# A change to a kernel

A Trainium2 kernel in raw Bass. Each change is traced through the code before it is run; then its result is given, and at the end why.

## The inputs

The reference program's inputs, by name, type and shape:

~~~text
L0_attn_x: float32 [8, 512, 128]
L0_attn_proj_mat: float32 [8, 128]
L0_attn_Wq: float32 [128, 128]
L0_attn_bq: float32 [128]
L0_attn_Wk: float32 [128, 128]
L0_attn_bk: float32 [128]
L0_attn_Wv: float32 [128, 128]
L0_attn_bv: float32 [128]
L0_attn_Wo: float32 [128, 128]
L0_attn_bo: float32 [128]
L0_ffn_W1: float32 [8, 128, 512]
L0_ffn_b1: float32 [8, 512]
L0_ffn_W2: float32 [8, 512, 128]
L0_ffn_b2: float32 [8, 128]
L0_ffn_Wr: float32 [128, 8]
L0_ffn_br: float32 [8]
~~~

## The kernel

This version passes the check below. Parts that the changes do not touch are left out, as marked.

~~~python
import math
from contextlib import ExitStack
import concourse.bass as bass
from concourse import mybir
F32 = mybir.dt.float32
U32 = mybir.dt.uint32
BF16 = mybir.dt.bfloat16
F16 = mybir.dt.float16
ALU = mybir.AluOpType
ACT = mybir.ActivationFunctionType
AX = mybir.AxisListType
P = 128
BATCH, LEN = 8, 512
LT = LEN // P
TILES = BATCH * LT
HEADS, DH = 16, 8
HG = 4
G = HEADS // HG
PADH = P // G
FEAT = 128
SPL = 3
PADW = PADH + DH
STK = SPL * SPL * DH
EXP, HID, HT = 8, 512, 4
UNITS = 16
UC = 1024
# ... lines 27 to 33 stand in the diff
TURN = 1.0 / (2.0 * math.pi * math.sqrt(DH))
MAGIC = 12582912.0
TWO_PI = 6.2831850051879883
EPS = 1e-5
KV_SCALE = 1.0 / FEAT
MAGIC_LAST = 0.5 - 1.0 / 256
TOPK = 2
ROWS = BATCH * LEN
REGION = ROWS + P
XW = P + 2
N_TILES = 72
UNROLL = 8
Y_RING = 4
RING_X = UNROLL
AT_W2, AT_B2, AT_B1 = HID, 2 * HID, 2 * HID + P
WROW = AT_B1 + HT
EARLY = HG * G * LEN // 2 // WROW
# ... lines 51 to 55 left out
def build(nc, x, proj, Wq, bq, Wk, bk, Wv, bv, Wo, bo, W1, b1, W2, b2, Wr, br,
          c_ident, c_negi, c_mask, c_iota, c_base, c_tile, c_tri, c_tok, c_pad, out):
    parts_dram = nc.dram_tensor("parts_dram", [BATCH, 2, SPL, P, LEN], BF16).ap()
# ... lines 59 to 63 left out
    with ctx:
        def sb(name, shape, dt=F32):
            return ctx.enter_context(nc.sbuf_tensor(name, shape, dt))
        def sem(name):
            return ctx.enter_context(nc.semaphore(name))
        ident = sb("ident", [P, P])
        negi = sb("negi", [P, P], F16)
        mask = sb("mask", [STK, SPL])
        ident4 = sb("ident4", [P, P])
        minus_2 = sb("minus_2", [P, P])
        minus_half = sb("minus_half", [P, 2])
        w_raw = sb("w_raw", [P, 4, P])
        wo_perm = sb("wo_perm", [P, P])
        wT = sb("wT", [P, 3, P])
        woT = sb("woT", [P, P])
        bqk = sb("bqk", [2, P])
        bqk_p = sb("bqk_p", [2, P])
        bqk_t = sb("bqk_t", [P, 2])
        bv_raw = sb("bv_raw", [P, P])
        bv_bc = sb("bv_bc", [P, LT, P])
        bo_bc = sb("bo_bc", [P, LT, P])
        pr = sb("pr", [STK, 3, FEAT])
        prb = sb("prb", [STK, 3, FEAT], BF16)
        proj_stk = sb("proj_stk", [STK, FEAT], BF16)
# ... lines 88 to 97 left out
        ends_u = sb("ends_u", [P, EXP], U32)
        xr_T = sb("xr_T", [P, LEN])
        lg = sb("lg", [P, LT, EXP])
        top8 = sb("top8", [P, LT, EXP])
        idx8 = sb("idx8", [P, LT, EXP], U32)
        hot = sb("hot", [P, TOPK, LT, EXP])
        picks = sb("picks", [P, LT * EXP], F16)
        slot_m = sb("slot_m", [P, LT, EXP])
        slot_k = sb("slot_k", [P, TOPK, LT, EXP])
        slots = sb("slots", [P, TOPK, LT], U32)
        best = sb("best", [P, TILES, TOPK])
        b1_raw = sb("b1_raw", [EXP * HT, P])
        b1_s = sb("b1_s", [P, EXP * HT])
        b2_s = sb("b2_s", [EXP, P])
# ... lines 112 to 117 stand in the diff
        qk_f = sb("qk_f", [P, 2, LEN])
        parts = sb("parts", [P, 2, SPL, LEN], BF16)
        weights_mem = sb("weights_mem", [P, EXP * WROW])
        stk = weights_mem[0:STK, 0:HG * G * LEN].bitcast(BF16).rearrange("p (s a g n) -> p s a g n", s=2, a=HG, g=G)
        v_pad = sb("v_pad", [P, LT, G, HG * PADW])
        turns = sb("turns", [P, 2, UC], F16)
        feats = sb("feats", [P, HALF, 2, UC])
        kvT = sb("kvT", [P, 2, FEAT])
        c_sum = sb("c_sum", [P, 1])
        kv_c = sb("kv_c", [P, P])
        kv_pad = sb("kv_pad", [P, 2, G, HG * PADW])
        outT = sb("outT", [P, LEN])
        y = sb("y", [P, LT, P])
        stats = sb("stats", [P, LT, 6])
# ... lines 132 to 149 left out
        tab_f = take(6 * N_TILES).rearrange("p (k i) -> p k i", k=6)
        tab_row = take(N_TILES).bitcast(U32)
        tab_e = take(N_TILES).bitcast(U32)
        gate = take(4 * TILES).rearrange("p (k t) -> p k t", k=4)
        y_back = take(Y_RING * TOPK * LEN).rearrange("p (r k t d) -> p r k t d", r=Y_RING, k=TOPK, t=LT)
        y_sum = take(2 * LEN).rearrange("p (r t d) -> p r t d", r=2, t=LT)
        stats_f = take(2 * LT * 6).rearrange("p (r t n) -> p r t n", r=2, t=LT)
        mv_f = take(2 * LT * 2).rearrange("p (r t n) -> p r t n", r=2, t=LT)
        rstd_f = take(2 * LT).rearrange("p (r t) -> p r t", r=2)
        shift_f = take(2 * LT).rearrange("p (r t) -> p r t", r=2)
        y_fin = take(2 * LEN).rearrange("p (r t d) -> p r t d", r=2, t=LT)
        ang = ctx.enter_context(nc.psum_tensor("ang", [P, 3, UC], F32))
        misc = ctx.enter_context(nc.psum_tensor("misc", [P, 2, 512], F32))
        banks = [ang[:, i // 2, (i % 2) * 512:(i % 2) * 512 + 512] for i in range(6)] + \
# ... lines 164 to 170 stand in the diff
            "lg_mm", "lg_ok", "top_ok", "idx_ok", "hot_ok", "picked", "rk_mm", "slot_ok", "slotk_ok", "slots_ok", "meta", "based",
            "xr_mm", "xr_ev", "x_kept", "scattered", "rt", "b1_mm", "b1_ok", "b2_mm", "b2_ok", "tab_ok", "pads_in",
            "gap_ok", "gap_exp", "gates_ok", "xT_t", "xT_e", "h_t", "h_e", "w_ok", "pads_at", "y_t", "y_e",
            "pick1", "pick2", "y_at_ok", "first_ok", "sum1", "sum2", "fin_stat", "fin_aggr", "fin_eps", "fin_rstd", "fin_mean", "fin_shift", "fin_ok", "wload", "xload", "v_zero", "held",
        )}
        stk_in = [[sem(f"stk_in{side}{g}") for g in range(HG)] for side in range(2)]
        w2_in = [sem(f"w2_in{part}") for part in range(2)]
        x_in_sem = [sem(f"x_tile_in{r}") for r in range(RING_X)]
        y_sem = [sem(f"y_sent{r}") for r in range(UNROLL)]
        fin_sem = [sem(f"stored{r}") for r in range(2)]
        y_in_sem = [sem(f"y_in{r}") for r in range(Y_RING)]
        block = ctx.enter_context(nc.Block())
        def wait(eng, name, per, b, off):
            sm = s[name] if isinstance(name, str) else name
            if isinstance(b, int):
                if per * b + off > 0:
                    eng.wait_ge(sm, per * b + off)
            else:
                eng.wait_ge(sm, b * per + off)
        def hold(eng, name, per, b, off):
            wait(eng, name, per, b, off)
            if not isinstance(b, int):
                eng.sem_inc(s["held"], 1)
        def back(i, r, n):
            return (i, r - n) if r >= n else (i - 1, r - n + UNROLL)
        def dense(pads):
            return pads.rearrange("p n (a w) -> p n a w", a=HG)[:, :, :, 0:DH]
        def gate_of(k, n, t):
            return gate[:, 2 + k, n * LT + t:n * LT + t + 1]
        def tile_steps(eng, steps):
            last = N_TILES // UNROLL
            steps(0, True, False)
            with eng.Fori(1, last - 1) as i:
                steps(i, False, False)
            steps(last - 1, False, False)
            steps(last, False, True)
        def entries(engine, table, i, most):
            cols = table[0:1, i * UNROLL:(i + 1) * UNROLL] if isinstance(i, int) \
                else table[0:1, bass.ds(i * UNROLL, UNROLL)]
            return nc.values_load_multi_w_load_instructions(cols, engines=[engine], min_val=0, max_val=most)[1]
        def sequences(eng, body):
            body(0, 0)
            with eng.Fori(0, (BATCH - 2) // RING) as i:
# ... lines 214 to 234 stand in the diff
                    dst = parts_dram[b, side].rearrange("i r n -> r i n")
                    sp.dma_start(dst, parts[:, side, :, :]).then_inc(s["parts_out"], 16)
                    hold(sp, "parts_out", 32, b, 16 * side + 16)
                def read(side, hg):
                    hold(sp, "angles", UNITS, b, HALF * side + 2 * hg + 2 - UNITS)
                    rows = parts_dram[b, side].rearrange("i (d h) n -> (i d) (h n)", d=DH)
                    src = rows[:, hg * G * LEN:(hg + 1) * G * LEN]
                    sp.dma_start(stk[:, side, hg, :, :].rearrange("p g n -> p (g n)"),
                                 src.unsqueeze(0).broadcast_to([SPL, SPL * DH, G * LEN]))\
                        .then_inc(stk_in[side][hg], 16)
                for side in range(2):
                    write(side)
                    for hg in range(HG):
                        read(side, hg)
            def load_x(b):
                hold(sp, "xT_mm", 1, b, 0)
                sp.dma_start(x_in[:, :, :], x_rows[b]).then_inc(s["xin_in"], 16)
            load_x(1)
            stack(0)
            for t in range(BATCH):
                sp.dma_start(x_all[:, t * LT:(t + 1) * LT, :], x_rows[t]).then_inc(s["xload"], 16)
            sp.dma_start(wr_s[:, :], Wr).then_inc(s["wload"], 16)
            sp.dma_start(br_bc[:, :], br.partition_broadcast(P)).then_inc(s["wload"], 16)
            for dst, src in ((iota[:, :], c_iota.partition_broadcast(P)), (base[:, :], c_base.partition_broadcast(P)),
                             (base_0[:, :], c_base.partition_broadcast(P)), (tile_no[:, :], c_tile.partition_broadcast(P)),
                             (tri[:, :], c_tri), (pad_rows[:, :], c_pad)):
                sp.dma_start(dst, src).then_inc(s["wload"], 16)
            sp.dma_start(rows_s[:, :, P:XW], c_tok).then_inc(s["wload"], 16)
            sp.dma_start(b1_raw[:, :], b1.rearrange("e (j p) -> (e j) p", p=P)).then_inc(s["wload"], 16)
            sp.dma_start(b2_s[:, :], b2).then_inc(s["wload"], 16)
            with sp.Fori(1, BATCH - 1) as b:
# ... lines 266 to 268 left out
            sp.dma_start(routed_dram[EXP * REGION:EXP * REGION + P, :], pad_rows[:, :]).then_inc(s["pads_in"], 16)
            for part, (lo, hi) in enumerate(((0, EARLY), (EARLY, EXP))):
                sp.wait_ge(s["angles"], UNITS * (BATCH - 1) + HALF * (part + 1))
                for x_e in range(lo, hi):
                    sp.dma_start(experts[:, x_e, AT_W2:AT_B2].rearrange("p (j d) -> p j d", j=HT),
                                 W2[x_e].rearrange("(j p) d -> p j d", p=P)).then_inc(w2_in[part], 16)
                sp.dma_start(experts[:, lo:hi, 0:HID], W1[lo:hi].rearrange("e d h -> d e h")).then_inc(s["w1_in"], 16)
            sp.wait_ge(s["pads_at"], 1)
            ends = nc.values_load_multi_w_load_instructions(
                ends_u[0:1, :], engines=[mybir.EngineType.SP], min_val=0, max_val=EXP * REGION - P)[1]
            for end in ends:
                sp.dma_start(routed_dram[bass.ds(end, P), :], pad_rows[:, :]).then_inc(s["pads_in"], 16)
            sp.wait_ge(s["tab_ok"], 2)
            rows = entries(mybir.EngineType.SP, tab_row, 0, (EXP + 1) * REGION - P)
            sp.wait_ge(s["scattered"], 16 * TOPK * TILES)
            sp.wait_ge(s["pads_in"], 16 * (EXP + 1))
            def load_tile(i, r, q, row):
                if q >= 0:
                    hold(sp, "xT_t", UNROLL, i, r + 1 - RING_X)
                    hold(sp, "y_at_ok", UNROLL, i, r + 1 - RING_X)
                sp.dma_start(xg[:, r, :], routed_dram[bass.ds(row, P), :]).then_inc(x_in_sem[r], 16)
            for r in range(UNROLL):
                load_tile(0, r, -1, rows[r])
            with sp.Fori(1, N_TILES // UNROLL) as i:
# ... lines 293 to 295 left out
            for r in range(UNROLL):
                sp.wait_ge(y_sem[r], 16 * N_TILES // UNROLL)
            back = expert_dram[0:TOPK * ROWS, :].rearrange("(k b t p) d -> b k p t d", k=TOPK, t=LT, p=P)
            for n in range(BATCH + Y_RING):
                if n < BATCH:
                    if n >= Y_RING:
                        sp.wait_ge(s["sum2"], n - Y_RING + 1)
                    for k in range(TOPK):
                        sp.dma_start(y_back[:, n % Y_RING, k, :, :], back[n, k]).then_inc(y_in_sem[n % Y_RING], 16)
                if n >= Y_RING:
                    m = n - Y_RING
                    sp.wait_ge(s["fin_ok"], m + 1)
                    sp.dma_start(out_rows[m], y_fin[:, m % 2, :, :]).then_inc(fin_sem[m % 2], 16)
            for r in range(2):
                sp.wait_ge(fin_sem[r], 16 * BATCH // 2)
        @block.tensor
        def _(pe):
# ... lines 313 to 322 stand in the diff
                for t in range(LT):
                    mm = pe.transpose(misc[:, 0, t * P:(t + 1) * P], x_in[:, t, :], ident[:, :])
                mm.then_inc(s["xT_mm"], 1)
            def project(side, bank, b, *free):
                wait(pe, "xT_ev", 1, b, 1)
                wait(pe, *free)
                pe.matmul(misc[:, bank, :], wT[:, side, :], xT[:, :], start=True, stop=True)\
                    .then_inc(s["kq"[side] + "_mm"], 1)
            def v_product(b, bank, *free):
                wait(pe, *free)
                for t in range(LT):
# ... lines 334 to 343 stand in the diff
                    wait(pe, stk_in[side][hg], 16, b, 16)
                wait(pe, "sines", UNITS, b, u - RING + 1)
                a = ang[:, slot(ph, u), :]
                if side == 0:
                    for t in range(2):
                        for g in range(G):
                            at = (t * G + g) * FEAT
                            tok = (2 * half + t) * P
                            mm = pe.matmul(a[:, at:at + FEAT], stk[:, 0, hg, g, tok:tok + P], proj_stk[:, :],
                                           start=(g == 0), stop=False, skip_group_check=True)
                else:
                    for t in range(2):
                        mm = pe.matmul(a[:, t * 512:(t + 1) * 512], proj_stk[:, :],
                                       stk[:, 1, hg, 2 * half + t, :], start=True, stop=False,
                                       skip_group_check=True)
                mm.then_inc(s["angles"], 1)
            def reduce_turns(b, ph, u):
                wait(pe, "rounded", UNITS, b, u + 1)
                for t in range(2):
                    mm = pe.matmul(ang[:, slot(ph, u), t * 512:(t + 1) * 512], negi[:, :],
                                   turns[:, u % 2, t * 512:(t + 1) * 512], start=False, stop=True,
                                   skip_group_check=True)
                mm.then_inc(s["reduced"], 1)
# ... lines 367 to 369 left out
            def kv_product(b, u, *free):
                hg, half = u // 2, u % 2
                squared(b, u)
                if u == 0:
                    wait(pe, "v_ev", 1, b, 1)
                    wait(pe, *free)
                for t in range(2):
                    for g in range(G):
                        at = (t * G + g) * FEAT
                        mm = pe.matmul(misc[32 * g:32 * g + 32, 0, 0:2 * FEAT].rearrange("p (a m) -> p a m", a=2),
                                       v_pad[:, 2 * half + t, g, hg * PADH:(hg + 1) * PADH],
                                       feats[:, u, :, at:at + FEAT],
# ... lines 382 to 384 left out
            def kv_turn(b):
                wait(pe, "kvT_ev", 1, b, 1)
                o = misc[:, 0, :]
                pe.matmul(o[:, 0:P], kvT[:, 0, :], ident[:, :], start=True, stop=True, skip_group_check=True)
                pe.matmul(o[:, P:2 * P], kvT[:, 1, :], ident4[:, :], start=True, stop=False, skip_group_check=True)
# ... lines 390 to 393 left out
            def c_product(b):
                wait(pe, "kv_ev", 1, b, 1)
                pe.matmul(misc[:, 0, 2 * P:2 * P + 2], kv_c[:, :], minus_half[:, :], start=True, stop=True)\
                    .then_inc(s["c_mm"], 1)
            def out_product(b, hg, a, *free):
                u = HALF + 2 * hg
                if a == 0:
                    wait(pe, "sines", UNITS, b, u + 2)
# ... lines 402 to 406 left out
                for g in range(G):
                    mm = pe.matmul(misc[32 * g:32 * g + 32, 1, :], kv_pad[:, a, g, hg * PADH:(hg + 1) * PADH],
                                   feats[:, 2 * hg + g // 2, a, (g % 2) * LEN:(g % 2 + 1) * LEN],
                                   start=(hg == 0 and a == 0), stop=(hg == HG - 1 and a == 1),
# ... lines 411 to 413 left out
            def wo_product(b):
                wait(pe, "out_ev", 1, b, 1)
                for t in range(LT):
                    mm = pe.matmul(misc[:, 1, t * P:(t + 1) * P], outT[:, t * P:(t + 1) * P], woT[:, :],
                                   start=True, stop=True)
                mm.then_inc(s["wo_mm"], 1)
            def rows_T(b, *free):
                wait(pe, "xn_ok", 1, b, 1)
                wait(pe, *free)
                for t in range(LT):
                    mm = pe.transpose(misc[:, 1, t * P:(t + 1) * P], rows_s[:, t, 0:P], ident[:, :])
                mm.then_inc(s["xr_mm"], 1)
            def logits(b, *free):
                wait(pe, "xr_ev", 1, b, 1)
                wait(pe, *free)
                for t in range(LT):
                    mm = pe.matmul(misc[:, 1, t * EXP:(t + 1) * EXP], xr_T[:, t * P:(t + 1) * P], wr_s[:, :],
                                   start=True, stop=True)
                mm.then_inc(s["lg_mm"], 1)
            def ranks(b, *free):
                wait(pe, "picked", 1, b, 1)
                wait(pe, *free)
                o = misc[:, 1, :]
# ... lines 437 to 440 left out
                              start=False, stop=False, skip_group_check=True)
                for t in range(LT):
                    mm = pe.matmul(o[:, n:n + EXP], ones_b[:, :], picks[:, t * EXP:(t + 1) * EXP],
                                   start=False, stop=(t == LT - 1), skip_group_check=True)
                mm.then_inc(s["rk_mm"], 1)
            def body(b, ph):
                first = isinstance(b, int) and b == 0
                last = isinstance(b, int) and b == BATCH - 1
                for u in range(UNITS):
                    angles(b, ph, u)
                    if not (first and u == 0):
                        reduce_turns(b, ph, u - 1)
                    if u == 0 and not first:
                        out_product(b - 1, 2, 0)
# ... lines 455 to 461 stand in the diff
                        out_product(b - 1, 3, 1)
                    if u in KV_STEP:
                        kv_product(b, KV_STEP.index(u), *(("v_ev", 1, b, 1) if last else ("xT_ev", 1, b, 2)))
                    if u == 4 and not first:
                        wo_product(b - 1)
                    if u == 6 and not last:
                        project(0, 1, b + 1, *(("v_ev", 1, b, 1) if first else ("y_ok", 1, b, 0)))
                    if u == 7 and not last:
                        project(1, 1, b + 1, "k_ev", 1, b, 2)
                    if u == 8 and not first:
                        rows_T(b - 1, *(("y_ok", 1, b, 0) if last else ("q_ev", 1, b, 2)))
                    if u == 9 and not first:
                        logits(b - 1, "xr_ev", 1, b, 0)
                    if u == 12:
                        kv_turn(b)
                        if not first:
                            ranks(b - 1, "lg_ok", 1, b, 0)
                    if u == 13:
                        out_product(b, 0, 0, *(("q_ev", 1, b, 2) if first else ("based", 1, b, 0)))
# ... lines 481 to 488 left out
            pe.wait_ge(s["setup"], N_SETUP)
# ... lines 490 to 496 left out
            def expert_biases(lo, hi):
                if lo == 0:
                    pe.wait_ge(s["sines"], UNITS * BATCH)
                    pe.transpose(banks[5][:, 0:EXP * HT], b1_raw[:, :], ident[0:EXP * HT, 0:EXP * HT])\
                        .then_inc(s["b1_mm"], 1)
                    pe.wait_ge(s["b1_ok"], 1)
                for x_e in range(lo, hi):
# ... lines 504 to 507 left out
                    pe.matmul(o, ident[0:EXP, x_e:x_e + 1].broadcast_to([EXP, P]), b2_s[:, :],
                              start=True, stop=False)
                    for j in range(HT):
                        mm = pe.matmul(o, b1_s[:, x_e * HT + j:x_e * HT + j + 1].broadcast_to([P, P]),
# ... lines 512 to 520 left out
            def x_turn(i, r):
                wait(pe, x_in_sem[r % RING_X], 16, i, 16 * (r // RING_X) + 16)
                wait(pe, "xT_e", UNROLL, i, r - 1)
                pe.transpose(xT_bank[r % 2][:, 0:P], xg[:, r % RING_X, 0:P], ident[:, :]).then_inc(s["xT_t"], 1)
# ... lines 525 to 553 left out
        def _(act):
            def out_evac(b):
                wait(act, "out_mm", HG, b, HG)
                wait(act, "c_ev", 1, b, 1)
                wait(act, "wo_mm", 1, b, 0)
                act.activation(outT[:, :], misc[:, 1, :], ACT.Identity, bias=c_sum[:, :]).then_inc(s["out_ev"], 1)
            def proj_evac(b, side, bank):
                wait(act, "kq"[side] + "_mm", 1, b, 1)
                wait(act, "split", 6, b, 3 * side - 3)
                wait(act, "parts_out", 32, b, 16 * side - 16)
                act.activation(parts[:, side, 0, :], misc[:, bank, :], ACT.Identity,
                               bias=bqk_t[:, side:side + 1], scale=TURN)
                act.activation(qk_f[:, side, :], misc[:, bank, :], ACT.Identity,
                               bias=bqk_t[:, side:side + 1], scale=TURN).then_inc(s["kq"[side] + "_ev"], 1)
            def sines(b, ph, u):
                wait(act, "reduced", UNITS, b, u + 1)
                if u < HALF:
                    wait(act, "out_mm", HG, b, u // 2 + 1 - HG)
                else:
                    wait(act, "kvT_mm", HALF, b, u - HALF + 1)
                a = ang[:, slot(ph, u), :]
                f = feats[:, u % HALF, :, :]
                act.activation(f[:, 0, :], a, ACT.Sin, scale=TWO_PI)
                act.activation(f[:, 1, :], a, ACT.Sin, scale=TWO_PI / 2).then_inc(s["sines"], 1)
            def rows_evac(b):
                wait(act, "xr_mm", 1, b, 1)
                act.activation(xr_T[:, :], misc[:, 1, :], ACT.Copy).then_inc(s["xr_ev"], 1)
            def keep_rows(b):
# ... lines 582 to 587 stand in the diff
            def body(b, ph):
                first = isinstance(b, int) and b == 0
                last = isinstance(b, int) and b == BATCH - 1
                for u in range(UNITS):
                    if u == 3 and not first:
                        out_evac(b - 1)
                    if u in (6, 7) and not last:
                        proj_evac(b + 1, u - 6, 1)
                    if u == 8 and not first:
                        rows_evac(b - 1)
                    if u == 10 and not first:
                        keep_rows(b - 1)
                    sines(b, ph, u)
            sequences(act, body)
# ... lines 602 to 637 left out
                act.wait_ge(s["fin_shift"], n + 1)
                if n >= 2:
                    act.wait_ge(fin_sem[n % 2], 16 * (n // 2))
                r = n % 2
                for t in range(LT):
                    ins = act.activation(y_fin[:, r, t, :], y_sum[:, r, t, :], ACT.Identity,
                                         bias=shift_f[:, r, t:t + 1], scale=rstd_f[:, r, t:t + 1])
                ins.then_inc(s["fin_ok"], 1)
            act.wait_ge(s["gates_ok"], 1)
            first_scaled(0)
            first_scaled(1)
            for n in range(BATCH):
                if n + 2 < BATCH:
                    first_scaled(n + 2)
# ... lines 652 to 692 stand in the diff
                    chain(dve.tensor_tensor(pr[:, i + 1, :], pr[:, i, :], prb[:, i, :], ALU.subtract))
            chain(dve.tensor_scalar(pr[:, 0, :], prb[:, 0, :], mask[:, 0:1], None, ALU.mult))
            chain(dve.scalar_tensor_tensor(out=pr[:, 1, :], in0=prb[:, 1, :], scalar=mask[:, 1:2],
                                           in1=pr[:, 0, :], op0=ALU.mult, op1=ALU.add))
# ... lines 697 to 702 stand in the diff
                dve.tensor_scalar(turns[:, u % 2, :], ang[:, slot(ph, u), :], MAGIC, -MAGIC, ALU.add, ALU.add)\
                    .then_inc(s["rounded"], 1)
            def square(b, u):
                if u % UNITS in POOL_SQ:
                    return
                wait(dve, "sines", UNITS, b, u + 1)
                f = feats[:, u % HALF, 1, :]
                dve.tensor_tensor(f, f, f, ALU.mult).then_inc(s["sq_v"], 1)
            def kvT_evac(b):
                wait(dve, "kvT_mm", HALF, b, HALF)
                dve.tensor_copy(kvT[:, :, :].rearrange("p a m -> p (a m)"), misc[:, 0, 0:2 * P])\
                    .then_inc(s["kvT_ev"], 1)
            def kv_evac(b):
                wait(dve, "kv_mm", 1, b, 1)
                wait(dve, "out_mm", HG, b, 0)
                dve.tensor_copy(kv_c[:, :], misc[:, 0, P:2 * P])
                dve.tensor_copy(dense(kv_pad[:, :, :, :].rearrange("p a g w -> p (a g) w")),
                                misc[:, 0, 0:2 * P].rearrange("p (g a d) -> p g a d", a=HG, d=DH))\
                    .then_inc(s["kv_ev"], 1)
            def c_evac(b):
                wait(dve, "c_mm", 1, b, 1)
                wait(dve, "out_ev", 1, b, 0)
                dve.tensor_copy(c_sum[:, :], misc[:, 0, 2 * P:2 * P + 1]).then_inc(s["c_ev"], 1)
            def v_evac(b, bank):
                wait(dve, "v_mm", 1, b, 1)
                dve.scalar_tensor_tensor(out=dense(v_pad[:, :, :, :].rearrange("p t g w -> p (t g) w")),
                                         in0=misc[:, bank, :].rearrange("p (g a d) -> p g a d", a=HG, d=DH),
                                         scalar=KV_SCALE,
                                         in1=bv_bc[:, :, :].rearrange("p t (g a d) -> p (t g) a d", a=HG, d=DH),
                                         op0=ALU.mult, op1=ALU.add).then_inc(s["v_ev"], 1)
# ... lines 733 to 737 left out
            def moments(b):
                hold(dve, "ln_stat", 1, b, 1)
# ... lines 740 to 742 left out
            def normalize(b):
# ... lines 744 to 746 left out
                for t in range(LT):
                    ins = dve.tensor_scalar(rows_s[:, t, 0:P], y[:, t, :], mv[:, t, 0:1], rstd[:, t:t + 1],
                                            ALU.subtract, ALU.mult)
                ins.then_inc(s["xn_ok"], 1)
            def over(v, shape):
                return v.broadcast_to(shape)
            tile8 = [P, LT, EXP]
            def take_logits(b):
                wait(dve, "lg_mm", 1, b, 1)
                dve.tensor_tensor(lg[:, :, :], misc[:, 1, 0:LT * EXP].rearrange("p (t e) -> p t e", e=EXP),
                                  over(br_bc[:, :].unsqueeze(1), tile8), ALU.add).then_inc(s["lg_ok"], 1)
            def largest(b):
                hold(dve, "lg_ok", 1, b, 1)
# ... lines 760 to 762 left out
            def which(b):
                hold(dve, "top_ok", 1, b, 1)
# ... lines 765 to 767 left out
            def chosen(b):
                wait(dve, "idx_ok", 1, b, 1)
                for k in range(TOPK):
                    ins = dve.tensor_tensor(hot[:, k, :, :], over(iota[:, :].unsqueeze(1), tile8),
# ... lines 772 to 783 left out
            def take_ranks(b):
                wait(dve, "rk_mm", 1, b, 1)
                wait(dve, "based", 1, b, 0)
                dve.tensor_tensor(slot_m[:, :, :], misc[:, 1, 0:n_picks].rearrange("p (t e) -> p t e", e=EXP),
                                  over(base[:, :].unsqueeze(1), tile8), ALU.add).then_inc(s["slot_ok"], 1)
            def slots_of_picks(b):
                wait(dve, "slot_ok", 1, b, 1)
                dve.tensor_tensor(base[:, :], misc[:, 1, n_picks:n_picks + EXP], base[:, :], ALU.add)\
                    .then_inc(s["based"], 1)
                for k in range(TOPK):
                    ins = dve.tensor_tensor(slot_k[:, k, :, :], hot[:, k, :, :], slot_m[:, :, :], ALU.mult)
                ins.then_inc(s["slotk_ok"], 1)
            def slot_numbers(b):
                wait(dve, "slotk_ok", 1, b, 1)
                with nc.allow_low_precision(reason="one whole number among zeros, kept exactly"):
                    dve.tensor_reduce(slots[:, :, :], slot_k[:, :, :, :], AX.X, ALU.add).then_inc(s["slots_ok"], 1)
            def residual(b):
                wait(dve, "wo_mm", 1, b, 1)
                dve.wait_ge(s["bo_ok"], BATCH)
                dve.wait_ge(s["wload"], 16 * N_WLOADS)
                xb = x_all[:, b * LT:(b + 1) * LT, :] if isinstance(b, int) else x_all[:, bass.ds(b * LT, LT), :]
                dve.tensor_tensor(y[:, :, :], misc[:, 1, :].rearrange("p (t d) -> p t d", t=LT), xb, ALU.add)\
# ... lines 806 to 811 stand in the diff
            def body(b, ph):
                first = isinstance(b, int) and b == 0
                last = isinstance(b, int) and b == BATCH - 1
                for u in range(UNITS):
                    for step, piece in (() if first else BEFORE_ROUND):
                        if u == step:
                            piece(b - 1)
                    round_turns(b, ph, u)
                    if u == 11:
                        kvT_evac(b)
                    for step, piece in (() if first else AFTER_ROUND):
                        if u == step:
                            piece(b - 1)
                    if u == 14:
                        c_evac(b)
                    if not (first and u < 2):
                        square(b, u - 2)
                    for step, piece in (() if first else AFTER_SQUARE):
                        if u == step:
                            piece(b - 1)
                    if u == 1 and not last:
                        x_evac(b + 1)
# ... lines 834 to 853 left out
            rchain(dve.tensor_tensor(cnt, base[:, :], base_0[:, :], ALU.subtract))
            rchain(dve.tensor_scalar(cnt, cnt, 1.0 / P, MAGIC_LAST, ALU.mult, ALU.add))
            rchain(dve.tensor_scalar(full, cnt, MAGIC, -MAGIC, ALU.add, ALU.add))
            src, dst = full, cum_a
            for d in (1, 2, 4):
                dve.tensor_copy(dst[:, 0:d], src[:, 0:d])
                rchain(dve.tensor_tensor(dst[:, d:EXP], src[:, d:EXP], src[:, 0:EXP - d], ALU.add))
                src, dst = dst, (cum_b if dst is cum_a else cum_a)
            cube = [P, N_TILES, EXP]
            rchain(dve.tensor_tensor(ended, over(tile_no[:, :].unsqueeze(2), cube), over(src.unsqueeze(1), cube),
                                     ALU.is_ge))
            e_f, start_f, in_use, e_w, row_f, spare_f = (tab_f[:, k, :] for k in range(6))
            rchain(dve.tensor_scalar(spare_f, tile_no[:, :], float(P), None, ALU.mult))
            rchain(dve.tensor_reduce(e_f, ended, AX.X, ALU.add))
            rchain(dve.tensor_tensor(ended, ended, over(full.unsqueeze(1), cube), ALU.mult))
            rchain(dve.tensor_reduce(start_f, ended, AX.X, ALU.add))
            rchain(dve.tensor_tensor(start_f, tile_no[:, :], start_f, ALU.subtract))
            rchain(dve.tensor_scalar(in_use, e_f, float(EXP), float(P), ALU.is_lt, ALU.mult))
            rchain(dve.tensor_tensor(start_f, start_f, in_use, ALU.mult))
            rchain(dve.scalar_tensor_tensor(out=row_f, in0=e_f, scalar=float(REGION), in1=start_f,
                                            op0=ALU.mult, op1=ALU.add))
# ... lines 875 to 877 left out
            dve.tensor_tensor(gate[:, 0, :], best[:, :, 1], best[:, :, 0], ALU.subtract).then_inc(s["gap_ok"], 1)
# ... lines 879 to 881 left out
            dve.tensor_tensor(gate[:, 3, :], gate[:, 1, :], gate[:, 2, :], ALU.mult).then_inc(s["gates_ok"], 1)
# ... lines 883 to 890 left out
            def relu(i, r):
# ... lines 892 to 894 left out
                dve.tensor_tensor(hidT[:, r % 2, :].rearrange("p (j n) -> p j n", j=HT),
                                  h_bank[r % 2].rearrange("p (j n) -> p j n", j=HT),
                                  over(w_now[:, r % W_RING, AT_B1:WROW].unsqueeze(2), cube), ALU.max)\
                    .then_inc(s["h_e"], 1)
            def target_1(i, r):
# ... lines 900 to 902 left out
                dve.scalar_tensor_tensor(out=spare[:, r, :], in0=xg[:, r, P:P + 1], scalar=0.0,
                                         in1=pick(spare_f, i, r, 1), op0=ALU.is_lt, op1=ALU.mult)\
                    .then_inc(s["pick1"], 1)
            def target_2(i, r):
                wait(dve, "pick1", UNROLL, i, r + 1)
                dve.scalar_tensor_tensor(out=first_pick[:, r, :], in0=first_pick[:, r, :], scalar=-float(ROWS),
                                         in1=xg[:, r, P + 1:XW], op0=ALU.mult, op1=ALU.add)\
# ... lines 910 to 933 left out
            for n in range(BATCH):
# ... lines 935 to 938 left out
                for t in range(LT):
                    ins = dve.scalar_tensor_tensor(out=y_sum[:, r, t, :], in0=y_back[:, n % Y_RING, 1, t, :],
                                                   scalar=gate_of(1, n, t), in1=y_back[:, n % Y_RING, 0, t, :],
                                                   op0=ALU.mult, op1=ALU.add)
                ins.then_inc(s["sum2"], 1)
                dve.wait_ge(s["sum2"], n + 1)
                for t in range(LT):
                    ins = dve.bn_stats(stats_f[:, r, t, :], y_sum[:, r, t, :])
                ins.then_inc(s["fin_stat"], 1)
                dve.wait_ge(s["fin_stat"], n + 1)
                for t in range(LT):
                    ins = dve.bn_aggr(mv_f[:, r, t, :], stats_f[:, r, t, :])
                ins.then_inc(s["fin_aggr"], 1)
        @block.gpsimd
# ... lines 953 to 968 stand in the diff
                wait(pool, "sines", UNITS, b, u + 1)
                f = feats[:, u % HALF, 1, :]
                pool.tensor_tensor(f, f, f, ALU.mult).then_inc(s["sq_p"], 1)
            def rsqrt(per, n, base):
                wait(pool, "ln_aggr", per, n, base + 1)
# ... lines 974 to 981 stand in the diff
                for u in range(UNITS):
                    if not (first and u < 2):
                        square(b, u - 2)
                    if first and u >= HALF:
                        pool.wait_ge(s["xload"], 16 * BATCH)
                        t = (u - HALF) * LT
                        xb = x_all[:, t:t + LT, :]
                        pool.tensor_tensor(xb, xb, bo_bc[:, :, :], ALU.add).then_inc(s["bo_ok"], 1)
# ... lines 990 to 996 stand in the diff
                hold(pool, "slots_ok", 1, b, 1)
                hold(pool, "meta", 1, b, 1)
                for t in range(LT):
                    pool.indirect_dma_start(routed_dram, bass.IndirectOffsetOnAxis(slots[:, k, t:t + 1], 0),
                                            rows_s[:, t, :], None).then_inc(s["scattered"], 16)
            sequences(pool, body)
            square(BATCH, -2)
            square(BATCH, -1)
            rsqrt(1, BATCH - 1, 0)
            for k in range(TOPK):
                send_rows(BATCH - 1, k)
            def steps(i, head, tail):
                for r in range(UNROLL):
                    if not (head and r < 1) and not (tail and r > 0):
                        j, q = back(i, r, 1)
                        hold(pool, "y_e", UNROLL, j, q + 1)
                        hold(pool, "y_at_ok", UNROLL, j, q + 1)
# ... lines 1014 to 1016 left out
            def scale_and_shift(n):
# ... lines 1018 to 1025 left out
                pool.tensor_tensor(shift_f[:, r, :], mv_f[:, r, :, 0], rstd_f[:, r, :], ALU.mult)\
                    .then_inc(s["fin_mean"], 1)
                pool.wait_ge(s["fin_mean"], n + 1)
                pool.tensor_tensor(shift_f[:, r, :], zero_t[:, :], shift_f[:, r, :], ALU.subtract)\
# ... lines 1030 to 1043 left out
def constants():
    import numpy as np
    mask = np.zeros((STK, SPL), np.float32)
    for r in range(STK):
        mask[r, r // (SPL * DH)] = 1.0
# ... lines 1049 to 1054 left out
    return [np.eye(P, dtype=np.float32), -np.eye(P, dtype=np.float16), mask,
# ... lines 1056 to 1073 left out
~~~

## The check

Each version is built for the chip and then run in the instruction-level simulator with its race detector on. The run must end, and the outputs must be finite and agree with the reference within bounds. A version can fail by a data race, a semaphore race, a deadlock, NaN or inf, wrong values, a read of memory that it has not written, or a refusal by the build. The simulator fills memory that was never written with NaN and refuses most reads of bytes that still belong to an earlier tile.

## Change 1, to the kernel above

~~~diff
--- before.py
+++ after.py
@@ -27,7 +27,7 @@
 HALF = UNITS // 2
 RING = 3
 KV_STEP = [3, 4, 5, 7, 8, 9, 10, 11]
-N_LOADS = 12
+N_LOADS = 6
 N_WLOADS = 11
 N_SETUP = 9
 POOL_SQ = (1, 3, 4, 6, 8, 10, 12)
@@ -112,6 +112,7 @@
         eps_t = sb("eps_t", [P, LT])
         half_t = sb("half_t", [P, LT])
         zero_t = sb("zero_t", [P, LT])
+        warm = sb("warm", [P, LT])
         x_all = sb("x_all", [P, TILES, P])
         x_in = sb("x_in", [P, LT, P])
         xT = sb("xT", [P, LEN])
@@ -164,7 +165,7 @@
                 [misc[:, i, :] for i in range(2)]
         xT_bank, h_bank, y_bank = banks[0:2], banks[2:4], banks[6:8]
         s = {n: sem(n) for n in (
-            "loads", "raw_T", "raw_ev", "pad_ok", "setup", "xin_in", "angles", "rounded", "reduced", "sines",
+            "loads", "loads_2", "consts", "raw_T", "raw_ev", "pad_ok", "setup", "xin_in", "angles", "rounded", "reduced", "sines",
             "sq_v", "sq_p", "xT_mm", "xT_ev", "q_mm", "q_ev", "k_mm", "k_ev", "v_mm", "v_ev",
             "kvT_mm", "kvT_ev", "kv_mm", "kv_ev", "c_mm", "c_ev", "out_mm", "out_ev", "wo_mm", "y_ok", "bo_ok",
             "ln_stat", "ln_aggr", "ln_eps", "ln_pow", "xn_ok", "split", "parts_out", "w1_in", "xnT_mm", "xnT_ev",
@@ -214,21 +215,28 @@
                 for r in range(RING):
                     body(i * RING + (r + 1), (r + 1) % RING)
             body(BATCH - 1, (BATCH - 1) % RING)
+        def split(eng, b, side):
+            wait(eng, "kq"[side] + "_ev", 1, b, 1)
+            f = qk_f[:, side, :]
+            p = parts[:, side, :, :]
+            n = 3 * side
+            eng.tensor_tensor(f, f, p[:, 0, :], ALU.subtract).then_inc(s["split"], 1)
+            hold(eng, "split", 6, b, n + 1)
+            eng.tensor_copy(p[:, 1, :], f).then_inc(s["split"], 1)
+            wait(eng, "split", 6, b, n + 2)
+            eng.tensor_tensor(p[:, 2, :], f, p[:, 1, :], ALU.subtract).then_inc(s["split"], 1)
         @block.sync
         def _(sp):
-            n = 0
+            for dst, src in ((ident[:, :], c_ident), (w_raw[:, 0, :], Wk), (w_raw[:, 1, :], Wq),
+                             (w_raw[:, 2, :], Wv), (bqk[0:1, :], bk.unsqueeze(0)), (bqk[1:2, :], bq.unsqueeze(0))):
+                sp.dma_start(dst, src).then_inc(s["loads"], 16)
             sp.dma_start(x_in[:, :, :], x_rows[0]).then_inc(s["xin_in"], 16)
             for dst, src in (
-                (ident[:, :], c_ident), (w_raw[:, 0, :], Wk), (w_raw[:, 1, :], Wq), (w_raw[:, 2, :], Wv),
-                (w_raw[:, 3, :], Wo), (bqk[0:1, :], bk.unsqueeze(0)), (bqk[1:2, :], bq.unsqueeze(0)),
-                (negi[:, :], c_negi), (mask[:, :], c_mask),
-                (pr[:, 0, :], proj.unsqueeze(0).broadcast_to([SPL * SPL, DH, FEAT])),
-                (bv_raw[:, :], bv.partition_broadcast(P)),
+                (mask[:, :], c_mask), (pr[:, 0, :], proj.unsqueeze(0).broadcast_to([SPL * SPL, DH, FEAT])),
+                (bv_raw[:, :], bv.partition_broadcast(P)), (negi[:, :], c_negi), (w_raw[:, 3, :], Wo),
                 (bo_bc[:, :, :], bo.unsqueeze(0).unsqueeze(0).broadcast_to([P, LT, P])),
             ):
-                sp.dma_start(dst, src).then_inc(s["loads"], 16)
-                n += 1
-            assert n == N_LOADS
+                sp.dma_start(dst, src).then_inc(s["loads_2"], 16)
             def stack(b):
                 def write(side):
                     hold(sp, "split", 6, b, 3 * side + 3)
@@ -313,10 +321,9 @@
             pe.wait_ge(s["loads"], 16 * N_LOADS)
             for i in range(3):
                 mm = pe.transpose(misc[:, 0, i * P:(i + 1) * P], w_raw[:, i, :], ident[:, :])
-            pe.wait_ge(s["pad_ok"], 2)
+            pe.wait_ge(s["pad_ok"], 1)
             mm = pe.transpose(misc[:, 0, 3 * P:3 * P + 2], bqk_p[:, :], ident[0:2, 0:2])
             mm.then_inc(s["raw_T"], 1)
-            pe.transpose(misc[:, 1, 0:P], wo_perm[:, :], ident[:, :]).then_inc(s["raw_T"], 1)
             def x_T(b, *free):
                 wait(pe, "xin_in", 16, b, 16)
                 wait(pe, *free)
@@ -334,10 +341,13 @@
                     mm = pe.matmul(misc[:, bank, t * P:(t + 1) * P], xT[:, t * P:(t + 1) * P], wT[:, 2, :],
                                    start=True, stop=True)
                 mm.then_inc(s["v_mm"], 1)
-            x_T(0, "raw_ev", 0, 0, 2)
-            project(0, 1, 0, "raw_ev", 0, 0, 2)
+            x_T(0, "raw_ev", 0, 0, 1)
+            project(0, 1, 0, "raw_ev", 0, 0, 1)
             project(1, 0, 0, "xT_ev", 0, 0, 1)
             v_product(0, 1, "k_ev", 0, 0, 1)
+            pe.wait_ge(s["pad_ok"], 2)
+            pe.wait_ge(s["q_ev"], 1)
+            pe.transpose(misc[:, 0, 0:P], wo_perm[:, :], ident[:, :]).then_inc(s["raw_T"], 1)
             def angles(b, ph, u):
                 side, hg, half = u // HALF, u % HALF // 2, u % 2
                 if half == 0:
@@ -455,7 +465,7 @@
                         out_product(b - 1, 2, 1)
                     if u == 1:
                         if not last:
-                            x_T(b + 1, *(("q_ev", 1, b, 1) if first else ("v_ev", 1, b, 1)))
+                            x_T(b + 1, *(("raw_ev", 1, b, 2) if first else ("v_ev", 1, b, 1)))
                         if not first:
                             out_product(b - 1, 3, 0)
                     if u == 2 and not first:
@@ -582,6 +592,8 @@
                 wait(act, "xn_ok", 1, b, 1)
                 xb = x_all[:, b * LT:(b + 1) * LT, :] if isinstance(b, int) else x_all[:, bass.ds(b * LT, LT), :]
                 act.activation(xb, rows_s[:, :, 0:P], ACT.Copy).then_inc(s["x_kept"], 1)
+            act.wait_ge(s["consts"], 1)
+            act.activation(warm[:, :], zero_t[:, :], ACT.Sin)
             act.wait_ge(s["setup"], 1)
             proj_evac(0, 0, 1)
             proj_evac(0, 1, 0)
@@ -652,41 +664,35 @@
                 final_norm(n)
         @block.vector
         def _(dve):
+            dve.memset(zero_t[:, :], 0.0).then_inc(s["consts"], 1)
             dve.memset(minus_2[:, :], -2.0)
             dve.memset(minus_half[:, :], -0.5)
             dve.memset(eps_t[:, :], EPS)
             dve.memset(ones_b[:, :], 1.0)
             dve.memset(half_t[:, :], -0.5)
-            dve.memset(zero_t[:, :], 0.0)
             dve.wait_ge(s["loads"], 16 * N_LOADS)
-            dve.tensor_scalar(ident4[:, :], ident[:, :], 4.0, None, ALU.mult)
-            dve.tensor_copy(wo_perm[:, :].rearrange("p (g a d) -> p g a d", a=HG, g=G),
-                            w_raw[:, 3, :].rearrange("p (a g d) -> p g a d", a=HG, g=G)).then_inc(s["pad_ok"], 1)
             dve.tensor_copy(bqk_p[:, :].rearrange("p (d h) -> p d h", d=DH),
                             bqk[:, :].rearrange("p (h d) -> p d h", d=DH)).then_inc(s["pad_ok"], 1)
-            for t in range(LT):
-                dve.tensor_scalar(bv_bc[:, t, :].rearrange("p (g a d) -> p g a d", a=HG, g=G),
-                                  bv_raw[:, :].rearrange("p (a g d) -> p g a d", a=HG, g=G), KV_SCALE, None,
-                                  ALU.mult)
             dve.wait_ge(s["raw_T"], 1)
             for a in range(2):
                 dve.tensor_copy(wT[:, a, :].rearrange("p (d h) -> p d h", d=DH),
                                 misc[:, 0, a * P:(a + 1) * P].rearrange("p (h d) -> p d h", d=DH))
-            dve.tensor_scalar(bqk_t[:, :], misc[:, 0, 3 * P:3 * P + 2], TURN, None, ALU.mult).then_inc(s["setup"], 1)
             dve.tensor_copy(wT[:, 2, :].rearrange("p (g a d) -> p g a d", a=HG, g=G),
-                            misc[:, 0, 2 * P:3 * P].rearrange("p (a g d) -> p g a d", a=HG, g=G))\
+                            misc[:, 0, 2 * P:3 * P].rearrange("p (a g d) -> p g a d", a=HG, g=G))
+            dve.tensor_scalar(bqk_t[:, :], misc[:, 0, 3 * P:3 * P + 2], TURN, None, ALU.mult)\
                 .then_inc(s["raw_ev"], 1)
-            dve.wait_ge(s["raw_T"], 2)
-            dve.tensor_copy(woT[:, :], misc[:, 1, 0:P]).then_inc(s["raw_ev"], 1)
+            dve.wait_ge(s["raw_ev"], 1)
+            dve.sem_inc(s["setup"], 1)
+            def x_evac(b):
+                wait(dve, "xT_mm", 1, b, 1)
+                dve.tensor_copy(xT[:, :], misc[:, 0, :]).then_inc(s["xT_ev"], 1)
+            x_evac(0)
             n_set = [1]
             def chain(ins):
                 n_set[0] += 1
                 ins.then_inc(s["setup"], 1)
                 dve.wait_ge(s["setup"], n_set[0])
-            def x_evac(b):
-                wait(dve, "xT_mm", 1, b, 1)
-                dve.tensor_copy(xT[:, :], misc[:, 0, :]).then_inc(s["xT_ev"], 1)
-            x_evac(0)
+            dve.wait_ge(s["loads_2"], 16 * N_LOADS)
             for i in range(SPL):
                 chain(dve.tensor_copy(prb[:, i, :], pr[:, i, :]))
                 if i < SPL - 1:
@@ -697,6 +703,15 @@
             chain(dve.scalar_tensor_tensor(out=proj_stk[:, :], in0=prb[:, 2, :], scalar=mask[:, 2:3],
                                            in1=pr[:, 1, :], op0=ALU.mult, op1=ALU.add))
             assert n_set[0] == N_SETUP
+            for side in range(2):
+                split(dve, 0, side)
+            dve.tensor_scalar(ident4[:, :], ident[:, :], 4.0, None, ALU.mult)
+            dve.tensor_copy(wo_perm[:, :].rearrange("p (g a d) -> p g a d", a=HG, g=G),
+                            w_raw[:, 3, :].rearrange("p (a g d) -> p g a d", a=HG, g=G)).then_inc(s["pad_ok"], 1)
+            for t in range(LT):
+                dve.tensor_scalar(bv_bc[:, t, :].rearrange("p (g a d) -> p g a d", a=HG, g=G),
+                                  bv_raw[:, :].rearrange("p (a g d) -> p g a d", a=HG, g=G), KV_SCALE, None,
+                                  ALU.mult)
             def round_turns(b, ph, u):
                 wait(dve, "angles", UNITS, b, u + 1)
                 wait(dve, "reduced", UNITS, b, u - 1)
@@ -806,6 +821,8 @@
                     .then_inc(s["y_ok"], 1)
             dve.wait_ge(s["v_zero"], 2)
             v_evac(0, 1)
+            dve.wait_ge(s["raw_T"], 2)
+            dve.tensor_copy(woT[:, :], misc[:, 0, 0:P]).then_inc(s["raw_ev"], 1)
             BEFORE_ROUND = ((6, moments), (10, take_logits), (11, chosen), (13, slots_of_picks))
             AFTER_ROUND = ((5, residual), (10, largest), (13, slot_numbers))
             AFTER_SQUARE = ((5, statistics), (7, normalize), (10, which), (11, pick_both), (12, take_ranks))
@@ -953,16 +970,6 @@
         def _(pool):
             pool.memset(v_pad[:, :, :, :], 0.0).then_inc(s["v_zero"], 1)
             pool.memset(kv_pad[:, :, :, :], 0.0).then_inc(s["v_zero"], 1)
-            def split(b, side):
-                wait(pool, "kq"[side] + "_ev", 1, b, 1)
-                f = qk_f[:, side, :]
-                p = parts[:, side, :, :]
-                n = 3 * side
-                pool.tensor_tensor(f, f, p[:, 0, :], ALU.subtract).then_inc(s["split"], 1)
-                hold(pool, "split", 6, b, n + 1)
-                pool.tensor_copy(p[:, 1, :], f).then_inc(s["split"], 1)
-                wait(pool, "split", 6, b, n + 2)
-                pool.tensor_tensor(p[:, 2, :], f, p[:, 1, :], ALU.subtract).then_inc(s["split"], 1)
             def square(b, u):
                 if u % UNITS not in POOL_SQ:
                     return
@@ -974,8 +981,6 @@
                 pool.tensor_tensor(rstd[:, :], mv[:, :, 1], eps_t[:, :], ALU.add).then_inc(s["ln_eps"], 1)
                 wait(pool, "ln_eps", per, n, base + 1)
                 pool.tensor_tensor(rstd[:, :], rstd[:, :], half_t[:, :], ALU.pow).then_inc(s["ln_pow"], 1)
-            split(0, 0)
-            split(0, 1)
             def body(b, ph):
                 first = isinstance(b, int) and b == 0
                 last = isinstance(b, int) and b == BATCH - 1
@@ -990,7 +995,7 @@
                     if u == 6 and not first:
                         rsqrt(1, b - 1, 0)
                     if u in (7, 9) and not last:
-                        split(b + 1, (u - 7) // 2)
+                        split(pool, b + 1, (u - 7) // 2)
                     if u in (14, 15) and not first:
                         send_rows(b - 1, u - 14)
             def send_rows(b, k):
~~~

### Trace

1. Hunks in order.
 - N_LOADS goes from 12 to 6.
 - `warm`, a [P, 4] fp32 buffer, is added.
 - Semaphores `loads_2` and `consts` are added.
 - `split` becomes a shared function taking an engine.
 - The SP loads become two groups on `loads` and `loads_2`, with x_in between them.
 - PE waits for `pad_ok` 1, and the Wo transpose moves after `v_product`, into misc bank 0.
 - `raw_ev` thresholds change for x_T(0), project(0) and x_T(1).
 - ACT gains a Sin of `zero_t` into `warm`.
 - DVE setup is reordered: `zero_t` comes first, wT and bqk_t share one `raw_ev`, `setup` is raised by `sem_inc`, and x_evac(0) comes earlier.
 - split(0, both sides), ident4, wo_perm and bv_bc move after the chains.
 - The woT evacuation moves after v_evac(0, 1).
 - Pool loses its two b=0 splits and passes itself to later ones.

2. Load counts. Group one is ident, Wk, Wq, Wv, bk, bq: six DMAs, so 96 on `loads`. Group two is mask, pr, bv_raw, negi, Wo, bo_bc: six, so 96 on `loads_2`. Both waits ask for 16 * 6 = 96, the full total, so no partial DMA can satisfy them. The first PE transposes read w_raw[0..2] and ident, all in group one. bqk_p needs bqk, also group one. mask, pr, Wo and bv_raw are read on DVE after `dve.wait_ge(s["loads_2"], 16 * N_LOADS)`. PE reads negi after `pe.wait_ge(s["setup"], N_SETUP)`, whose chains follow that wait. Pool reads bo_bc at u >= 8 of body 0, after square(0, 3) has waited for `sines`, which descends from those chains.

3. `setup` count. `dve.sem_inc(s["setup"], 1)` gives 1. The loop gives three copies and two subtracts (6), then the three mask steps give 9 = N_SETUP. Does a sequencer increment run ahead of the data? `dve.wait_ge(s["raw_ev"], 1)` precedes it, and raw_ev is attached to the bqk_t instruction, behind the wT copies in DVE's FIFO. ACT's wait for setup 1 therefore covers bqk_t. PE's project waits for raw_ev 1, which covers wT.

4. Early PSUM use by hand. PE writes bank 0 columns 0..385, and DVE reads them and raises raw_ev to 1. x_T(0) waits for raw_ev 1 and writes bank 0; x_evac(0) reads it and gives xT_ev 1. project(0, 1, 0) writes bank 1. project(1, 0, 0) writes bank 0 after xT_ev 1. v_product writes bank 1 after k_ev 1. PE then waits for pad_ok 2 and q_ev 1 before the Wo transpose into bank 0, so ACT has finished reading q. DVE reads bank 0 after raw_T 2 and raises raw_ev to 2. The next bank 0 writer is x_T(1) at u=1, waiting for `("raw_ev", 1, b, 2)` = 2. In bank 1, project(0, 1, 1) at u=6 waits for v_ev 1. No collision.

5. Is there a cycle? DVE's split waits for k_ev 1 and q_ev 1. ACT gives them after setup 1, k_mm and q_mm. PE issues both products before it waits for pad_ok 2, so DVE passes both splits and writes wo_perm for pad_ok 2. PE transposes, raw_T reaches 2, and DVE's wait after v_evac ends. v_evac needs v_mm, issued before PE's pad_ok wait, and v_zero 2 from Pool's memsets. No cycle.

6. `split` counts with two incrementing engines. DVE makes 1..3 for side 0 and 4..6 for side 1, with waits at 1, 2, 4, 5. Pool's first increment needs k_ev 2, from ACT at u=6 after sines(0..5). Those need reduced, which needs rounded from DVE, behind all six splits on the same FIFO. Pool's first wait is then 6 + 1 = 7. SP's waits for 3 and 6 are met by DVE alone. Inside split, f is reread after split n+1 and p1 after n+2, so those same-engine dependences have waits.

7. Constants. `zero_t` is written with consts 1, and ACT waits for that before reading it. `warm` is never read. The ident4 write sits before wo_perm on DVE, so PE's pad_ok 2 covers it before kv_turn. woT is covered by raw_ev 2 before wo_product. The split operands are SBUF and legal for DVE.

8. bv_bc: who orders its write with its read? The new writer is the last DVE setup work:
 `dve.tensor_scalar(bv_bc[:, t, :]..., KV_SCALE, None, ALU.mult)` for t = 0..3, with no increment. Only definitions follow in the printed lines, then `dve.wait_ge(s["v_zero"], 2)` and `v_evac(0, 1)`, which waits for v_mm 1 and reads `in1=bv_bc[:, :, :]...`. v_zero comes from Pool memsets that wait for nothing. v_mm comes from v_product, which PE issues before its pad_ok 2 wait. pad_ok 2 itself is attached to wo_perm, ahead of the bv_bc writes, so it says nothing about them either.

9. Could FIFO order alone suffice? The Trainium skill's VectorE page says the DRAIN does not make a same-engine read after write safe: without a semaphore the next op can read a stale tail. At t=3 the writer of bv_bc[:, 3, :] is directly in front of v_evac, with only sequencer waits between, and both waits may already be satisfied. In the old text the bv_bc writes preceded the `chain` calls, whose waits on later DVE increments proved them complete. The move removes that cover. The printed code elsewhere guards such pairs: `hold(dve, "lg_ok", 1, b, 1)`, `dve.wait_ge(s["sum2"], n + 1)`, and the waits inside split.

10. After v_evac, woT is copied from PSUM into a buffer that DVE does not read. Nothing there repairs the pair, since the read has already been issued.

11. Weighing. Counts, banks and progress all hold, and space grows by 16 bytes of data per partition. The one open access is DVE's bv_bc write followed by DVE's read in v_evac(0, 1) with no semaphore path. It is unordered on every schedule, and the race detector should meet it during setup before any output exists. Values might still be right in the simulator, so the forecast is a data race on bv_bc. The remaining doubt is whether the detector accepts program order within DVE.

Verdict before the run: it fails with a data race (chance of passing: 17 in 100).

### Result

The version failed with a data race.

~~~text
RaceCondition: Single-core race (core 0)
READ(bv_bc) without proper synchronization with prior op WRITE(bv_bc) which is DVE instruction #29, but this READ is only synchronized with DVE instructions through #25.
Prior Instruction I-4319 : DVE TensorScalarPtr out=[dt.float32@bv_bc_set:[[512, 128], [1, 128]]] in=[dt.float32@bv_raw_set:[[128, 128], [8, 4], [32, 4], [1, 8]], 0.0078125] op0=AluOpType.mult reverse0=False op1=AluOpType.bypass reverse1=False apply_transpose=False is_tensor_scalar_addr=False is_scalar_tensor_tensor=False is_tensor_tensor_scan=False negate_second_output=False 
Current Instruction I-4325 : DVE TensorScalarPtr wait:S[v_mm]>=1 out=[dt.float32@v_pad_set:[[2560, 128], [40, 64], [1, 8]]] in=[dt.float32@misc_set+512:[[1024, 128], [1, 512]], 0.0078125, dt.float32@bv_bc_set:[[512, 128], [1, 512]]] op0=AluOpType.mult reverse0=False op1=AluOpType.add reverse1=False apply_transpose=False is_tensor_scalar_addr=False is_scalar_tensor_tensor=True is_tensor_tensor_scan=False negate_second_output=False  update:S[v_ev]++1
~~~

## Trying a fix

Steps 8 and 9 found it: the WRITE, #29, is the t=0 `bv_bc` instruction, and the READ is `v_evac(0, 1)`, waiting on `v_mm`. DVE's proof ends at #25, side 1's `split` copy. A completion increment on the last `bv_bc` write and a wait before the read are needed.

~~~diff
--- before.py
+++ after.py
@@ -710,7 +710,8 @@
                             w_raw[:, 3, :].rearrange("p (a g d) -> p g a d", a=HG, g=G)).then_inc(s["pad_ok"], 1)
             for t in range(LT):
-                dve.tensor_scalar(bv_bc[:, t, :].rearrange("p (g a d) -> p g a d", a=HG, g=G),
-                                  bv_raw[:, :].rearrange("p (a g d) -> p g a d", a=HG, g=G), KV_SCALE, None,
-                                  ALU.mult)
+                ins = dve.tensor_scalar(bv_bc[:, t, :].rearrange("p (g a d) -> p g a d", a=HG, g=G),
+                                        bv_raw[:, :].rearrange("p (a g d) -> p g a d", a=HG, g=G), KV_SCALE, None,
+                                        ALU.mult)
+            ins.then_inc(s["consts"], 1)
             def round_turns(b, ph, u):
                 wait(dve, "angles", UNITS, b, u + 1)
@@ -821,4 +822,5 @@
                     .then_inc(s["y_ok"], 1)
             dve.wait_ge(s["v_zero"], 2)
+            dve.wait_ge(s["consts"], 2)
             v_evac(0, 1)
             dve.wait_ge(s["raw_T"], 2)
~~~

The t=3 write raises `consts` to 2, and DVE waits for 2 before `v_evac(0, 1)`, so all four in-order writes are covered. ACT still waits for 1; the second increment follows the counted `zero_t` increment. DVE's wait depends only on its own earlier work, so it adds no cycle. No buffer or semaphore is added. The remaining risk is a later race hidden by this setup failure, perhaps around the moved splits or Wo transpose. Chance of passing: 86 in 100.

The patched version passed the check.

The run confirms that `consts` 2 orders the `bv_bc` writes before `v_evac(0, 1)`; the feared later race in the moved splits or Wo transpose did not appear in the simulator, and the patched version was not run on a chip. The patch cures the fault with one needed completion wait. It keeps every moved line and gives up only the freedom to issue `v_evac(0, 1)` before the t = 3 write completes.

## Why change 1 failed

The deciding rule is in the message: a same-engine read needs a wait or an explicit drain that reaches the write. The Trainium skill's VectorE page agrees that DRAIN does not make this safe. Before the change, the `chain` waits protected `bv_bc`. Harm on a chip is unclear (not run): t = 3 is adjacent, but the reader reaches its columns only after 384 elements, whereas the page's stale cases read fresh bytes at once.

The trace in hindsight. The forecast was right. Steps 8 and 9 hold and decide the case. One slip, in step 1: "`raw_ev` thresholds change for x_T(0), project(0) and x_T(1)". x_T(1) waited on `q_ev` 1 before and now waits on `raw_ev` 2; step 4 uses the right value. The doubt in step 11, whether the detector accepts program order within DVE, is settled: it does not. Step 9 stressed t = 3, while the message names t = 0; the patched version waits on the t = 3 write, which covers the earlier three.

To carry over. When writes move later on an engine, past the waits that used to prove them complete, find a semaphore wait or an explicit drain that reaches the last write before the first read, even on the same engine.
